# A change to a kernel

A Trainium2 kernel in Tile for eight cores. Each change is traced through the code before it is run; then its result is given, and at the end why.

## The inputs

From the reference program:

~~~python
kernel_name = 'mk_decoder_postln_d1_seqx_r8_ccca5e'
~~~

The reference program's inputs, by name, type and shape, before any split over the cores:

~~~text
x: bfloat16 [8, 128, 256]
fside_S2_0: bfloat16 [128]
ctx_2048: bfloat16 [8, 128, 256]
L0_attn_Wq: bfloat16 [256, 256]
L0_attn_bq: bfloat16 [256]
L0_attn_Bq: bfloat16 [16, 256]
L0_attn_Aq: bfloat16 [256, 16]
L0_attn_Wk: bfloat16 [256, 256]
L0_attn_bk: bfloat16 [256]
L0_attn_Bk: bfloat16 [16, 256]
L0_attn_Ak: bfloat16 [256, 16]
L0_attn_Wv: bfloat16 [256, 256]
L0_attn_bv: bfloat16 [256]
L0_attn_Bv: bfloat16 [16, 256]
L0_attn_Av: bfloat16 [256, 16]
L0_attn_Wo: bfloat16 [256, 256]
L0_attn_bo: bfloat16 [256]
L0_attn_Bo: bfloat16 [16, 256]
L0_attn_Ao: bfloat16 [256, 16]
L0_xattn_k: bfloat16 [16, 256]
L0_ffn_wg: bfloat16 [256, 8]
L0_ffn_w1: bfloat16 [8, 128, 256]
L0_ffn_w2: bfloat16 [8, 256, 128]
~~~

## The kernel

This version passes the check below.

~~~python
import concourse.bass as bass
import concourse.tile as tile
from concourse import mybir
from concourse.replica_groups import get_cc_xor_peer_info
F32 = mybir.dt.float32
BF = mybir.dt.bfloat16
ALU = mybir.AluOpType
ACTF = mybir.ActivationFunctionType
AX = mybir.AxisListType
ENG = mybir.EngineType
BIG = 1e30
EPS = 1e-5
def input_shard_spec():
    full = ("core_a", "core_b", "hbm")
    return {"x": (full, None, None), "ctx_2048": (full, None, None)}
def bcast(ap, axis, n):
    a = ap.unsqueeze(axis)
    shape = list(a.shape)
    shape[axis] = n
    return a.to_broadcast(shape)
def kernel(tc: tile.TileContext, ins: dict, outs: list) -> None:
    nc = tc.nc
    out = outs[0]
    pe, dve, act, pool, sp = nc.tensor, nc.vector, nc.scalar, nc.gpsimd, nc.sync
    with (
        tc.tile_pool(name="const", bufs=1) as cst,
        tc.tile_pool(name="ps", bufs=8, space=bass.MemoryType.PSUM) as psp,
        tc.manual_schedule(engines={ENG.PE, ENG.Activation, ENG.DVE, ENG.Pool, ENG.SP}),
    ):
        cnt = [0]
        def sb(shape, dtype=BF, name="t"):
            cnt[0] += 1
            return cst.tile(shape, dtype, name=f"{name}{cnt[0]}", tag=f"{name}{cnt[0]}")
        def ps(shape, dtype=F32):
            cnt[0] += 1
            return psp.tile(shape, dtype, name=f"ps{cnt[0]}", tag="bank")
        def flip(t):
            a = t[:]
            return bass.AP(a.tensor, a.offset + 127, [list(a.ap[0]), [128, 2], [-1, 128]])
        def halves(ap):
            return ap.rearrange("p (c l) -> p c l", c=2)
        every = sb([128, 8, 256], BF, "every")
        x_sb = sb([128, 256], BF, "x")
        W = {n: sb([128, 2, 256], BF, "W" + n) for n in "qkvo"}
        Bqk = sb([128, 256], BF, "Bqk")
        Aqk = sb([128, 2, 128], BF, "Aqk")
        AzT = sb([128, 2, 256], BF, "AzT")
        uT = sb([128, 128], BF, "uT")
        Bv = sb([128, 256], BF, "Bv")
        Bo = sb([128, 256], BF, "Bo")
        Avo = sb([128, 2, 128], BF, "Avo")
        bvo = sb([128, 2, 2], BF, "bvo")
        ident = sb([128, 128], BF, "ident")
        nident = sb([128, 128], BF, "nident")
        warm = sb([128, 512], BF, "warm")
        dve.memset(Bqk[:], 0.0)
        dve.memset(Aqk[:], 0.0)
        pool.memset(ident[:], 1.0)
        pool.affine_select(out=ident[:], in_=ident[:], pattern=[[1, 128]], compare_op=ALU.is_equal,
                           fill=0.0, base=0, channel_multiplier=-1)
        dve.memset(AzT[:], 0.0)
        dve.memset(uT[64:128, :], 1.0)
        dve.memset(warm[:], 0.0)
        dve.memset(Avo[:], 0.0)
        dve.memset(Bv[:], 0.0)
        dve.memset(Bo[:], 0.0)
        wv = lambda n: ins[f"L0_attn_W{n}"].rearrange("(c p) d -> p c d", p=128)
        aw = lambda n: ins[f"L0_attn_A{n}"].rearrange("(c p) r -> p c r", p=128)
        brow = lambda n: ins[f"L0_attn_b{n}"][:].unsqueeze(0)
        bcol = lambda n: ins[f"L0_attn_b{n}"].rearrange("(c p) -> p c", p=128)
        def twice_a(t, n):
            return Aqk[:, :, 32 * t:32 * t + 16], Aqk[:, :, 32 * t + 16:32 * t + 32]
        def dup_b(eng, t, n):
            src = ins[f"L0_attn_B{n}"][:, :]
            eng.dma_start(Bqk[32 * t:32 * t + 32, :], bass.AP(src.tensor, src.offset, [[0, 2], [256, 16], [1, 256]]))
        act.dma_start(W["q"][:], wv("q"))
        sp.dma_start(x_sb[:], ins["x"].rearrange("b s d -> (b s) d"))
        sp.dma_start(W["k"][:], wv("k"))
        dup_b(act, 0, "q")
        act.dma_start(Aqk[:, :, 0:16], aw("q"))
        dup_b(sp, 1, "k")
        pool.dma_start(Aqk[:, :, 32:48], aw("k"))
        sp.dma_start(W["v"][:], wv("v"))
        pool.dma_start(AzT[64:65, 0, :], brow("q"))
        pool.dma_start(AzT[64:65, 1, :], brow("k"))
        act.preload_act_table_set("natural_log_exp_and_others")
        sp.dma_start(Avo[:, :, 0:16], aw("v"))
        sp.dma_start(Bv[0:16, :], ins["L0_attn_Bv"][:, :])
        ctx = sb([128, 256], BF, "ctx")
        sp.dma_start(ctx[:], ins["ctx_2048"].rearrange("b s d -> (b s) d"))
        c8 = nc.dram_tensor("c8", [8, 16, 256], BF, kind="Internal")
        sp.dma_start(c8[:, :, :], ins["ctx_2048"].rearrange("b (h i) d -> (b i) h d", i=8))
        pool.dma_start(bvo[:, 0, :], bcol("v"))
        pool.dma_start(bvo[:, 1, :], bcol("o"))
        kap = ins["L0_xattn_k"][:, :]
        T = sb([128, 16, 256], BF, "T")
        kz = sb([1, 384], BF, "kz")
        pool.memset(kz[:], 0.0)
        sp.dma_start(W["o"][:], wv("o"))
        sp.dma_start(kz[:, 128:384], kap[0:1, 0:256])
        sp.dma_start(T[:, 1:8, :], bass.AP(kap.tensor, kap.offset + 129, [[1, 128], [256, 7], [1, 256]]))
        sp.dma_start(T[:, 8:16, :], bass.AP(kap.tensor, kap.offset + 129 + 256 * 7, [[1, 128], [256, 8], [1, 256]]))
        sp.dma_start(Avo[:, :, 32:48], aw("o"))
        sp.dma_start(Bo[32:48, :], ins["L0_attn_Bo"][:, :])
        kzap = kz[:]
        sp.dma_start(T[:, 0, :], bass.AP(kzap.tensor, kzap.offset + 1, [list(kzap.ap[0]), [1, 128], [1, 256]]))
        x1r = sb([128, 8, 256], BF, "x1r")
        c8ap = c8[:, :, :]
        for h2 in range(2):
            sp.dma_start(x1r[64 * h2:64 * h2 + 64].rearrange("p a l -> p (a l)"),
                         bass.AP(c8ap.tensor, c8ap.offset + 2048 * h2, [[0, 8], [4096, 8], [1, 2048]]))
        w1 = sb([128, 8, 256], BF, "w1")
        sp.dma_start(w1[:], ins["L0_ffn_w1"].rearrange("e h d -> h e d"))
        w2 = sb([128, 8, 2, 128], BF, "w2")
        sp.dma_start(w2[:], ins["L0_ffn_w2"].rearrange("e (p s) h -> p e s h", s=2))
        wg = sb([128, 2, 8], BF, "wg")
        sp.dma_start(wg[:], ins["L0_ffn_wg"].rearrange("(c p) e -> p c e", p=128))
        skip = sb([128, 1], BF, "skip")
        sp.dma_start(skip[:], ins["fside_S2_0"][:].unsqueeze(1))
        pool.memset(nident[:], -1.0)
        pool.affine_select(out=nident[:], in_=nident[:], pattern=[[1, 128]], compare_op=ALU.is_equal,
                           fill=0.0, base=0, channel_multiplier=-1)
        vones = sb([128, 16, 17], BF, "vones")
        pool.memset(vones[:], 1.0)
        emask = sb([128, 1], F32, "emask")
        omask = sb([128, 1], F32, "omask")
        nlo = sb([128, 1], F32, "nlo")
        i3 = ident[:].rearrange("p (a b d) -> p a b d", b=2, d=16)
        dve.reduce_sum(omask[:], i3[:, :, 1, :], axis=AX.XY)
        dve.reduce_sum(emask[:], i3[:, :, 0, :], axis=AX.XY)
        dve.tensor_scalar(nlo[:], omask[:], -1.0, None, ALU.mult)
        epst = sb([128, 1], F32, "eps")
        dve.memset(epst[:], EPS)
        CR = sb([128, 3, 128], BF, "CR")
        dve.memset(CR[:], -1.0 / 256)
        dve.tensor_scalar(CR[:, 1, :], ident[:], -1.0 / 256, None, ALU.add)
        CRr = [CR[:, 1:3, :].rearrange("p a b -> p (a b)"), CR[:, 0:2, :].rearrange("p a b -> p (a b)")]
        pw = ps([128, 512])
        for _ in range(5):
            pe.matmul(pw[:], warm[:, 0:128], warm[:], start=True, stop=True)
        def transposes(src, n=2):
            p = ps([128, n, 128], BF)
            for c in range(n):
                pe.transpose(p[:, c, :], src(c), ident[:])
            return p
        p = transposes(lambda c: x_sb[:, c * 128:(c + 1) * 128])
        xT = sb([128, 2, 128], BF, "xT")
        dve.tensor_copy(xT[:], p[:])
        WT = {n: sb([128, 2, 256], BF, "WT" + n) for n in "qkvo"}
        for n in "qk":
            p = ps([128, 2, 256], BF)
            for dc in range(2):
                for oc in range(2):
                    pe.transpose(p[:, dc, oc * 128:(oc + 1) * 128], W[n][:, oc, dc * 128:(dc + 1) * 128], ident[:])
            (dve.tensor_copy if n == "q" else act.copy)(WT[n][:], p[:])
        pbt = transposes(lambda c: Bqk[:, c * 128:(c + 1) * 128])
        BT = sb([128, 2, 128], BF, "BT")
        dve.tensor_copy(BT[:], pbt[:])
        for t in range(2):
            dve.tensor_copy(Aqk[:, :, 32 * t + 16:32 * t + 32], Aqk[:, :, 32 * t:32 * t + 16])
        pat_ = transposes(lambda c: Aqk[:, c, :])
        for t in range(2):
            act.mul(AzT[32 * t:32 * t + 32, t, :], pat_[32 * t:32 * t + 32].rearrange("p c o -> p (c o)"), 0.5)
        pu = ps([128, 128])
        for c in range(2):
            pe.matmul(pu[:], BT[:, c, :], xT[:, c, :], start=c == 0, stop=c == 1)
        uhi = sb([128, 128], BF, "uhi")
        dve.tensor_copy(uhi[0:64, :], pu[0:64, :])
        dve.scalar_tensor_tensor(uT[0:64, :], uhi[0:64, :], nlo[0:64, :], pu[0:64, :], ALU.mult, ALU.add)
        qT = sb([128, 2, 128], BF, "qT")
        kEO = sb([128, 2, 2, 128], BF, "kEO")
        pqk = []
        for t, n in enumerate("qk"):
            pp = ps([128, 2, 128])
            for oc in range(2):
                O = slice(oc * 128, oc * 128 + 128)
                for dc in range(2):
                    pe.matmul(pp[:, oc, :], WT[n][:, dc, O], xT[:, dc, :], start=oc == 0 and dc == 0, stop=False)
            pqk.append(pp)
        for t in range(2):
            for oc in range(2):
                O = slice(oc * 128, oc * 128 + 128)
                pe.matmul(pqk[t][:, oc, :], AzT[:, t, O], uT[:], start=False, stop=oc == 1)
        act.copy(qT[:], pqk[0][:])
        dve.tensor_scalar(kEO[:, :, 0, :], pqk[1][:], emask[:], None, ALU.mult)
        act.mul(kEO[:, :, 1, :], pqk[1][:], omask[:])
        mx = sb([128, 4, 4], BF, "mx")
        PT = sb([128, 4, 4, 128], BF, "PT")
        pS = [ps([128, 4, 128]) for _ in range(4)]
        R = [slice(32 * r, 32 * r + 32) for r in range(4)]
        for c in range(2):
            for r in range(4):
                pe.matmul(pS[r][:, 2 * c:2 * c + 2, :], qT[R[r], c, :], kEO[R[r], c, :, :], start=c == 0, stop=c == 1,
                          tile_position=(32 * r, 0))
        for r in range(4):
            dve.reduce_max(mx[:, r, :], pS[r][:], axis=AX.X)
        pST = {}
        def st(rs):
            for r in rs:
                pST[r] = ps([128, 4, 128])
            for c in range(2):
                for b in range(2):
                    for r in rs:
                        pe.matmul(pST[r][:, 2 * c + b, :], kEO[R[r], c, b, :], qT[R[r], c, :],
                                  start=c == 0 and b == 0, stop=False, tile_position=(32 * r, 0))
        def submax(r):
            for j in range(4):
                pe.matmul(pST[r][:, j, :], mx[:, r, j:j + 1].to_broadcast([128, 128]), nident[:], start=False, stop=j == 3)
        def expo(r):
            act.activation(PT[:, r, :, :], pST[r][:], ACTF.Exp, scale=0.25)
        def av(r):
            for c in range(2):
                for b in range(2):
                    j = 2 * c + b
                    pe.matmul(pa[:, r, j, :], PT[:, r, j, :], vones[:, 8 * c + 2 * r + b, :], start=j == 0, stop=j == 3)
        st((0, 1))
        patv = ps([128, 256])
        for c in range(2):
            pe.matmul(patv[:, c * 128:(c + 1) * 128], Avo[:, c, :], ident[:], start=c == 0, stop=c == 1)
        ATv = sb([128, 256], BF, "ATv")
        act.mul(ATv[:], patv[:], 0.5)
        p = ps([128, 2, 256])
        for dc in range(2):
            D = slice(dc * 128, dc * 128 + 128)
            for oc in range(2):
                pe.matmul(p[:, dc, oc * 128:(oc + 1) * 128], W["v"][:, oc, D], ident[:], start=dc == 0 and oc == 0, stop=False)
            pe.matmul(p[:, dc, :], Bv[:, D], ATv[:], start=False, stop=dc == 1)
        act.copy(WT["v"][:], p[:])
        submax(0)
        expo(0)
        pv = ps([128, 256])
        for c in range(2):
            pe.matmul(pv[:, c * 128:(c + 1) * 128], bvo[:, 0, c:c + 1].to_broadcast([128, 128]), ident[:], start=c == 0, stop=False)
        for dc in range(2):
            pe.matmul(pv[:], xT[:, dc, :], WT["v"][:, dc, :], start=False, stop=dc == 1)
        act.copy(vones[:, :, 0:16], pv[:].rearrange("p (h d) -> p h d", d=16))
        submax(1)
        expo(1)
        st((2, 3))
        pa = ps([128, 4, 4, 17])
        av(0)
        pato = ps([128, 256])
        for c in range(2):
            pe.matmul(pato[:], Avo[:, c, :], CRr[c], start=c == 0, stop=c == 1)
        ATo = sb([128, 256], BF, "ATo")
        act.mul(ATo[:], pato[:], 0.5)
        submax(2)
        expo(2)
        av(1)
        p = ps([128, 2, 256])
        for dc in range(2):
            D = slice(dc * 128, dc * 128 + 128)
            for oc in range(2):
                pe.matmul(p[:, dc, :], W["o"][:, oc, D], CRr[oc], start=dc == 0 and oc == 0, stop=False)
            pe.matmul(p[:, dc, :], Bo[:, D], ATo[:], start=False, stop=dc == 1)
        submax(3)
        expo(3)
        act.copy(WT["o"][:], p[:])
        av(2)
        po = ps([128, 256])
        for c in range(2):
            pe.matmul(po[:], xT[:, c, :], CRr[c], start=c == 0, stop=False)
        for c in range(2):
            pe.matmul(po[:], bvo[:, 1, c:c + 1].to_broadcast([128, 128]), CRr[c], start=False, stop=False)
        av(3)
        a_sb = sb([128, 2, 4, 32], BF, "a")
        rec = sb([128, 4, 4], F32, "rec")
        for r in range(4):
            dve.reciprocal(rec[:, r, :], pa[:, r, :, 16])
            dve.tensor_tensor(a_sb[:, :, r, :].rearrange("p c (b d) -> p c b d", d=16),
                              pa[:, r, :, 0:16].rearrange("p (c b) d -> p c b d", b=2),
                              bcast(rec[:, r, :].rearrange("p (c b) -> p c b", b=2), 3, 16), ALU.mult)
        p = transposes(lambda c: a_sb[:, c].rearrange("p r e -> p (r e)"))
        aT = sb([128, 2, 128], BF, "aT")
        dve.tensor_copy(aT[:, 0, :], p[:, 0, :])
        act.copy(aT[:, 1, :], p[:, 1, :])
        for c in range(2):
            pe.matmul(po[:], aT[:, c, :], WT["o"][:, c, :], start=False, stop=c == 1)
        ctxr = sb([128, 256], BF, "ctxr")
        pool.tensor_copy(flip(ctxr), halves(ctx[:]))
        p = transposes(lambda c: ctxr[:, c * 128:(c + 1) * 128])
        cT = sb([128, 2, 128], BF, "cT")
        act.copy(cT[:], p[:])
        crep = sb([128, 2, 16, 8, 8], BF, "crep")
        Rwp = sb([128, 8, 128], BF, "Rwp")
        pool.memset(Rwp[:], 0.0)
        pool.memset(every[:], 0.0)
        for c in range(2):
            pool.tensor_copy(crep[:, c].rearrange("p h j i -> p (h j) i"), bcast(cT[:, c, :], 2, 8))
        for hs in (slice(0, 8), slice(8, 16)):
            pool.affine_select(out=T[:, hs, 0:128], in_=T[:, hs, 0:128], pattern=[[0, 8], [1, 128]],
                               compare_op=ALU.is_ge, fill=0.0, base=-127, channel_multiplier=1)
        gsum = sb([128, 16], F32, "gsum")
        dve.reduce_sum(gsum[:], ident[:].rearrange("p (a b) -> p a b", b=8), axis=AX.X)
        pairm = sb([128, 8], F32, "pairm")
        dve.tensor_tensor(pairm[:], gsum[:, 0:8], gsum[:, 8:16], ALU.add)
        m16 = sb([128, 2, 8], F32, "m16")
        dve.reduce_sum(m16[:], ident[:].rearrange("p (a b i) -> p a i b", a=2, i=8), axis=AX.X)
        sel = sb([128, 2, 8, 8], F32, "sel")
        dve.tensor_copy(sel[:], bcast(m16[:], 2, 8))
        G = sb([128, 16, 8], BF, "G")
        dve.tensor_copy(G[:], bcast(gsum[:], 2, 8))
        CRp = sb([128, 2, 256], BF, "CRp")
        dve.memset(CRp[:], -1.0 / 256)
        for s in range(2):
            dve.tensor_scalar(CRp[:, s, :].rearrange("p (a b) -> p a b", b=2)[:, :, s], ident[:], -1.0 / 256, None, ALU.add)
        z1 = sb([128, 256], BF, "z1")
        po2 = halves(po[:])
        zf = flip(z1)
        dve.tensor_copy(zf[:, 0, :], po2[:, 0, :])
        act.copy(zf[:, 1, :], po2[:, 1, :])
        def rstd(p, bias, name):
            junk = sb([128, 256], BF, name + "j")
            ss = sb([128, 1], F32, name + "s")
            act.activation(junk[:], p, ACTF.Square, accum_out=ss[:])
            lv = sb([128, 1], F32, name + "l")
            act.activation(lv[:], ss[:], ACTF.Ln, scale=1.0 / 256, bias=bias)
            rs = sb([128, 1], F32, name + "r")
            act.activation(rs[:], lv[:], ACTF.Exp, scale=-0.5)
            return rs
        rs1 = rstd(po[:], epst[:], "ln1")
        vT = ps([128, 2, 128], BF)
        for c in range(2):
            pe.transpose(vT[:, c, :], z1[:, c * 128:(c + 1) * 128], ident[:])
        KV = sb([128, 2, 16, 8, 8], BF, "KV")
        for hh in range(2):
            for c in range(2):
                for h2 in range(2):
                    h = 8 * h2 + 4 * hh
                    dve.tensor_tensor(KV[:, c, h:h + 4], crep[:, c, h:h + 4],
                                      bcast(vT[:, c, 8 * h:8 * h + 32].rearrange("p (h i) -> p h i", i=8), 2, 8), ALU.mult)
        y1 = sb([128, 256], BF, "y1")
        act.mul(y1[:], po[:], rs1[:])
        rm = sb([128, 8], F32, "rm")
        act.mul(rm[:], pairm[:], rs1[:])
        prr = ps([128, 8])
        pe.matmul(prr[:], sel[:].rearrange("p a j i -> p (a j i)"), rm[:], start=True, stop=True)
        sk = sb([128, 256], BF, "sk")
        pool.tensor_tensor(sk[:], z1[:], ctxr[:], ALU.mult)
        skrs = sb([128, 1], F32, "skrs")
        pool.tensor_tensor(skrs[:], rs1[:], skip[:], ALU.mult)
        Gs = sb([128, 128], BF, "Gs")
        act.mul(Gs[:], G[:].rearrange("p a b -> p (a b)"), skrs[:])
        Z = sb([128, 8, 256], BF, "Z")
        px = ps([128, 256])
        py = {}
        def conv(g):
            py[g] = ps([128, 2, 256])
            for u in range(2):
                for h2 in range(2):
                    h = 8 * h2 + 2 * g + u
                    O = slice(64 * h2, 64 * h2 + 64)
                    kv = lambda c: KV[:, c, h].rearrange("p j i -> p (j i)")
                    pe.matmul(py[g][O, u, :], kv(0), T[:, h, :], start=u == 0, stop=False, tile_position=(0, 64 * h2))
                    pe.matmul(py[g][O, u, 128:256], kv(1), T[:, h, 0:128], start=False, stop=u == 1, tile_position=(0, 64 * h2))
        def gatez(g):
            S = slice(2 * g, 2 * g + 2)
            if g % 2 == 0:
                dve.tensor_tensor(Z[:, S, :], py[g][:], x1r[:, S, :], ALU.mult)
            else:
                yb = sb([128, 2, 256], BF, "yb")
                act.copy(yb[:], py[g][:])
                dve.tensor_tensor(Z[:, S, :], yb[:], x1r[:, S, :], ALU.mult)
        def isum(g):
            for u in range(2):
                pr = 2 * g + u
                pe.matmul(px[:], Rwp[:, pr, :], Z[:, pr, :], start=False, stop=pr == 7)
        conv(0)
        conv(1)
        a = Rwp[:]
        dve.tensor_tensor(bass.AP(a.tensor, a.offset, [list(a.ap[0]), [136, 8], [64, 2], [1, 8]]),
                          bcast(gsum[:].rearrange("p (a j) -> p a j", j=8), 1, 8),
                          bcast(bcast(prr[:], 2, 2), 3, 8), ALU.mult)
        gatez(0)
        gatez(1)
        pe.matmul(px[:], ident[:], y1[:], start=True, stop=False)
        pg = ps([128, 256])
        pe.matmul(pg[:], Gs[:], sk[:], start=True, stop=True)
        sg = sb([128, 256], BF, "sg")
        act.copy(sg[:], pg[:])
        sks = sb([128, 256], BF, "sks")
        pool.tensor_tensor(sks[:], sg[:], ctxr[:], ALU.mult)
        conv(2)
        isum(0)
        conv(3)
        gatez(2)
        gatez(3)
        isum(1)
        w1T = sb([128, 2, 8, 128], BF, "w1T")
        w2T = sb([128, 8, 256], BF, "w2T")
        for g in range(4):
            p = ps([128, 2, 2, 128], BF)
            for u in range(2):
                for dc in range(2):
                    pe.transpose(p[:, dc, u, :], w1[:, 2 * g + u, dc * 128:(dc + 1) * 128], ident[:])
            act.copy(w1T[:, :, 2 * g:2 * g + 2, :], p[:])
        pe.matmul(halves(px[:]), ident[:], flip(sks), start=False, stop=False)
        isum(2)
        isum(3)
        for g in range(4):
            p = ps([128, 2, 256])
            for u in range(2):
                for s in range(2):
                    pe.matmul(p[:, u, :], w2[:, 2 * g + u, s, :], CRp[:, s, :], start=u == 0 and s == 0, stop=u == 1 and s == 1)
            act.copy(w2T[:, 2 * g:2 * g + 2, :], p[:])
        st2 = sb([128, 6], F32, "st2")
        dve.bn_stats(st2[:], px[:])
        mv = sb([128, 2], F32, "mv")
        dve.bn_aggr(mv[:], st2[:])
        z2 = sb([128, 256], BF, "z2")
        pz = ps([128, 2, 128], BF)
        for c in range(2):
            C = slice(c * 128, c * 128 + 128)
            dve.tensor_scalar(z2[:, C], px[:, C], mv[:, 0:1], None, ALU.subtract)
            pe.transpose(pz[:, c, :], z2[:, C], ident[:])
        eps3 = sb([128, 1], F32, "eps3")
        pool.tensor_scalar(eps3[:], mv[:, 1:2], EPS, EPS, ALU.add, ALU.mult)
        z2T = sb([128, 2, 128], BF, "z2T")
        dve.tensor_copy(z2T[:], pz[:])
        pgate = ps([128, 8])
        for dc in range(2):
            pe.matmul(pgate[:], z2T[:, dc, :], wg[:, dc, :], start=dc == 0, stop=dc == 1)
        m8 = sb([128, 8], F32, "m8")
        dve.max(m8[:], pgate[:])
        dve.memset(m8[:, 4:8], 3.0e38)
        g2 = sb([128, 8], F32, "g2")
        dve.match_replace(g2[:], m8[:], pgate[:], -3.0e38)
        neg = sb([128, 8], BF, "neg")
        dve.tensor_scalar(neg[:], g2[:], -3.0e38, -BIG, ALU.not_equal, ALU.mult)
        hT = sb([128, 8, 128], BF, "hT")
        ph = [ps([128, 4, 128]) for _ in range(2)]
        for g in range(2):
            for u in range(4):
                for dc in range(2):
                    pe.matmul(ph[g][:, u, :], w1T[:, dc, 4 * g + u, :], z2T[:, dc, :], start=u == 0 and dc == 0, stop=False)
        pf = ps([128, 256])
        pe.matmul(pf[:], ident[:], z2[:], start=True, stop=False)
        for g in range(2):
            for u in range(4):
                e = 4 * g + u
                pe.matmul(ph[g][:, u, :], neg[:, e:e + 1].to_broadcast([128, 128]), ident[:], start=False, stop=u == 3)
        for g in range(2):
            for v in range(2):
                e = 4 * g + 2 * v
                if g == 0:
                    act.activation(hT[:, e:e + 2, :], ph[g][:, 2 * v:2 * v + 2, :], ACTF.Relu)
                else:
                    dve.tensor_scalar(hT[:, e:e + 2, :], ph[g][:, 2 * v:2 * v + 2, :], 0.0, None, ALU.max)
        order = [0, 1, 4, 5, 2, 3, 6, 7]
        for e in order:
            pe.matmul(pf[:], hT[:, e, :], w2T[:, e, :], start=False, stop=e == order[-1])
        y3 = sb([128, 256], BF, "y3")
        with tc.collective(replica_groups=[list(range(8))], shared_outs=[every[:]], sems=1) as cc:
            rs3 = rstd(pf[:], eps3[:], "ln3")
            dve.tensor_scalar(y3[:, 0:128], pf[:, 0:128], rs3[:], None, ALU.mult)
            act.mul(y3[:, 128:256], pf[:, 128:256], rs3[:])
            (recv,) = cc.sems
            for arm in tc.SwitchCoreId([ENG.Pool], n=128):
                rank = arm.logical % 8
                peer = get_cc_xor_peer_info(arm.logical, rank)
                cc.remote_dma(every[:, rank, :], y3[:], remote_sem=recv, pid=peer.peer_pid,
                              routing_id=peer.peer_routing_id, dma_engine_mask=peer.peer_dma_mask)
                if rank == 0:
                    total = 0
                    for r in range(8):
                        total += bin(get_cc_xor_peer_info(arm.logical + r, r).peer_dma_mask).count("1")
                    cc.wait_inc(recv, total, acquire=[every[:]])
        sp.dma_start(out[:, :, :].rearrange("b s d -> s b d"), every[:])
~~~

## The check

Each version is built for the chip and then run in the instruction-level simulator with its race detector on. The run must end, and the outputs must be finite and agree with the reference within bounds. A version can fail by a data race, a semaphore race, a deadlock, NaN or inf, wrong values, a read of memory that it has not written, or a refusal by the build. The simulator fills memory that was never written with NaN and refuses most reads of bytes that still belong to an earlier tile. Tile gives a tile its slot at its first write; tiles of one tag take their slots in the order in which the code first writes them, while other ready work may be reordered; a deadlock over slots is found when the kernel is built. The race detector takes semaphore waits and drains, with what follows from them, as order. Queue order serves between TensorE's matmuls and transposes, except in the row-tile case below; on another engine it does not order a compute instruction's write after an earlier compute instruction's read, whatever the distance. It also counts as data races, when nothing orders them, two engines on one PSUM bank and 32-partition quadrant, reads included; two matmuls from different row tiles of one tiling mode into one bank and quadrant; and two Pool instructions in which different Q7 cores both read or both write the same 16 partitions, the cores being counted from each operand's start partition. A wait on an engine's compute instruction covers its earlier compute instructions. Most reads of SBUF or PSUM bytes last written under another tensor's name are refused, padding included.

## Change 1, to the kernel above

~~~diff
--- before.py
+++ after.py
@@ -48,60 +48,60 @@
         uT = sb([128, 128], BF, "uT")
         Bv = sb([128, 256], BF, "Bv")
         Bo = sb([128, 256], BF, "Bo")
-        Avo = sb([128, 2, 128], BF, "Avo")
+        Av = sb([128, 2, 128], BF, "Av")
+        Ao = sb([128, 2, 128], BF, "Ao")
         bvo = sb([128, 2, 2], BF, "bvo")
         ident = sb([128, 128], BF, "ident")
         nident = sb([128, 128], BF, "nident")
-        warm = sb([128, 512], BF, "warm")
+        warm = sb([128, 256], BF, "warm")
+        dve.memset(warm[:], 0.0)
         dve.memset(Bqk[:], 0.0)
-        dve.memset(Aqk[:], 0.0)
         pool.memset(ident[:], 1.0)
         pool.affine_select(out=ident[:], in_=ident[:], pattern=[[1, 128]], compare_op=ALU.is_equal,
                            fill=0.0, base=0, channel_multiplier=-1)
+        dve.memset(Aqk[:], 0.0)
         dve.memset(AzT[:], 0.0)
         dve.memset(uT[64:128, :], 1.0)
-        dve.memset(warm[:], 0.0)
-        dve.memset(Avo[:], 0.0)
+        dve.memset(Av[:], 0.0)
         dve.memset(Bv[:], 0.0)
+        dve.memset(Ao[:], 0.0)
         dve.memset(Bo[:], 0.0)
         wv = lambda n: ins[f"L0_attn_W{n}"].rearrange("(c p) d -> p c d", p=128)
         aw = lambda n: ins[f"L0_attn_A{n}"].rearrange("(c p) r -> p c r", p=128)
         brow = lambda n: ins[f"L0_attn_b{n}"][:].unsqueeze(0)
         bcol = lambda n: ins[f"L0_attn_b{n}"].rearrange("(c p) -> p c", p=128)
-        def twice_a(t, n):
-            return Aqk[:, :, 32 * t:32 * t + 16], Aqk[:, :, 32 * t + 16:32 * t + 32]
         def dup_b(eng, t, n):
             src = ins[f"L0_attn_B{n}"][:, :]
             eng.dma_start(Bqk[32 * t:32 * t + 32, :], bass.AP(src.tensor, src.offset, [[0, 2], [256, 16], [1, 256]]))
         act.dma_start(W["q"][:], wv("q"))
         sp.dma_start(x_sb[:], ins["x"].rearrange("b s d -> (b s) d"))
+        dup_b(sp, 1, "k")
+        dup_b(act, 0, "q")
+        pool.dma_start(Aqk[:, :, 32:48], aw("k"))
         sp.dma_start(W["k"][:], wv("k"))
-        dup_b(act, 0, "q")
-        act.dma_start(Aqk[:, :, 0:16], aw("q"))
-        dup_b(sp, 1, "k")
-        pool.dma_start(Aqk[:, :, 32:48], aw("k"))
-        sp.dma_start(W["v"][:], wv("v"))
+        sp.dma_start(Aqk[:, :, 0:16], aw("q"))
+        act.dma_start(W["v"][:], wv("v"))
         pool.dma_start(AzT[64:65, 0, :], brow("q"))
         pool.dma_start(AzT[64:65, 1, :], brow("k"))
         act.preload_act_table_set("natural_log_exp_and_others")
-        sp.dma_start(Avo[:, :, 0:16], aw("v"))
-        sp.dma_start(Bv[0:16, :], ins["L0_attn_Bv"][:, :])
         ctx = sb([128, 256], BF, "ctx")
         sp.dma_start(ctx[:], ins["ctx_2048"].rearrange("b s d -> (b s) d"))
+        pool.dma_start(Av[:, :, 0:16], aw("v"))
+        pool.dma_start(Bv[0:16, :], ins["L0_attn_Bv"][:, :])
+        pool.dma_start(bvo[:, 0, :], bcol("v"))
+        pool.dma_start(bvo[:, 1, :], bcol("o"))
+        sp.dma_start(W["o"][:], wv("o"))
+        sp.dma_start(Ao[:, :, 32:48], aw("o"))
+        sp.dma_start(Bo[32:48, :], ins["L0_attn_Bo"][:, :])
         c8 = nc.dram_tensor("c8", [8, 16, 256], BF, kind="Internal")
         sp.dma_start(c8[:, :, :], ins["ctx_2048"].rearrange("b (h i) d -> (b i) h d", i=8))
-        pool.dma_start(bvo[:, 0, :], bcol("v"))
-        pool.dma_start(bvo[:, 1, :], bcol("o"))
         kap = ins["L0_xattn_k"][:, :]
         T = sb([128, 16, 256], BF, "T")
         kz = sb([1, 384], BF, "kz")
         pool.memset(kz[:], 0.0)
-        sp.dma_start(W["o"][:], wv("o"))
         sp.dma_start(kz[:, 128:384], kap[0:1, 0:256])
         sp.dma_start(T[:, 1:8, :], bass.AP(kap.tensor, kap.offset + 129, [[1, 128], [256, 7], [1, 256]]))
         sp.dma_start(T[:, 8:16, :], bass.AP(kap.tensor, kap.offset + 129 + 256 * 7, [[1, 128], [256, 8], [1, 256]]))
-        sp.dma_start(Avo[:, :, 32:48], aw("o"))
-        sp.dma_start(Bo[32:48, :], ins["L0_attn_Bo"][:, :])
         kzap = kz[:]
         sp.dma_start(T[:, 0, :], bass.AP(kzap.tensor, kzap.offset + 1, [list(kzap.ap[0]), [1, 128], [1, 256]]))
         x1r = sb([128, 8, 256], BF, "x1r")
@@ -120,24 +120,25 @@
         pool.memset(nident[:], -1.0)
         pool.affine_select(out=nident[:], in_=nident[:], pattern=[[1, 128]], compare_op=ALU.is_equal,
                            fill=0.0, base=0, channel_multiplier=-1)
+        ctxr = sb([128, 256], BF, "ctxr")
+        pool.tensor_copy(flip(ctxr), halves(ctx[:]))
         vones = sb([128, 16, 17], BF, "vones")
         pool.memset(vones[:], 1.0)
-        emask = sb([128, 1], F32, "emask")
-        omask = sb([128, 1], F32, "omask")
+        eo = sb([128, 2], F32, "eo")
+        dve.reduce_sum(eo[:], ident[:].rearrange("p (a b d) -> p b a d", b=2, d=16), axis=AX.XY)
         nlo = sb([128, 1], F32, "nlo")
-        i3 = ident[:].rearrange("p (a b d) -> p a b d", b=2, d=16)
-        dve.reduce_sum(omask[:], i3[:, :, 1, :], axis=AX.XY)
-        dve.reduce_sum(emask[:], i3[:, :, 0, :], axis=AX.XY)
-        dve.tensor_scalar(nlo[:], omask[:], -1.0, None, ALU.mult)
+        dve.tensor_scalar(nlo[:], eo[:, 1:2], -1.0, None, ALU.mult)
         epst = sb([128, 1], F32, "eps")
         dve.memset(epst[:], EPS)
         CR = sb([128, 3, 128], BF, "CR")
-        dve.memset(CR[:], -1.0 / 256)
-        dve.tensor_scalar(CR[:, 1, :], ident[:], -1.0 / 256, None, ALU.add)
+        for j in range(3):
+            dve.tensor_scalar(CR[:, j, :], ident[:], float(j == 1), -1.0 / 256, ALU.mult, ALU.add)
         CRr = [CR[:, 1:3, :].rearrange("p a b -> p (a b)"), CR[:, 0:2, :].rearrange("p a b -> p (a b)")]
-        pw = ps([128, 512])
-        for _ in range(5):
-            pe.matmul(pw[:], warm[:, 0:128], warm[:], start=True, stop=True)
+        def warmup(n, w=128):
+            pw = ps([128, 256])
+            for _ in range(n):
+                pe.matmul(pw[:, 0:w], warm[:, 0:128], warm[:, 0:w], start=True, stop=True)
+        warmup(9, 256)
         def transposes(src, n=2):
             p = ps([128, n, 128], BF)
             for c in range(n):
@@ -147,43 +148,78 @@
         xT = sb([128, 2, 128], BF, "xT")
         dve.tensor_copy(xT[:], p[:])
         WT = {n: sb([128, 2, 256], BF, "WT" + n) for n in "qkvo"}
-        for n in "qk":
+        def wtrans(n, evac):
             p = ps([128, 2, 256], BF)
             for dc in range(2):
                 for oc in range(2):
                     pe.transpose(p[:, dc, oc * 128:(oc + 1) * 128], W[n][:, oc, dc * 128:(dc + 1) * 128], ident[:])
-            (dve.tensor_copy if n == "q" else act.copy)(WT[n][:], p[:])
+            evac(WT[n][:], p[:])
+        def dup(t):
+            dve.tensor_copy(Aqk[:, :, 32 * t + 16:32 * t + 32], Aqk[:, :, 32 * t:32 * t + 16])
+        warmup(2)
+        wtrans("q", dve.tensor_copy)
+        dup(1)
+        warmup(2)
         pbt = transposes(lambda c: Bqk[:, c * 128:(c + 1) * 128])
         BT = sb([128, 2, 128], BF, "BT")
         dve.tensor_copy(BT[:], pbt[:])
-        for t in range(2):
-            dve.tensor_copy(Aqk[:, :, 32 * t + 16:32 * t + 32], Aqk[:, :, 32 * t:32 * t + 16])
+        dup(0)
+        wtrans("k", act.copy)
+        pu = ps([128, 128])
+        for c in range(2):
+            pe.matmul(pu[:], BT[:, c, :], xT[:, c, :], start=c == 0, stop=c == 1)
         pat_ = transposes(lambda c: Aqk[:, c, :])
         for t in range(2):
             act.mul(AzT[32 * t:32 * t + 32, t, :], pat_[32 * t:32 * t + 32].rearrange("p c o -> p (c o)"), 0.5)
-        pu = ps([128, 128])
-        for c in range(2):
-            pe.matmul(pu[:], BT[:, c, :], xT[:, c, :], start=c == 0, stop=c == 1)
         uhi = sb([128, 128], BF, "uhi")
         dve.tensor_copy(uhi[0:64, :], pu[0:64, :])
         dve.scalar_tensor_tensor(uT[0:64, :], uhi[0:64, :], nlo[0:64, :], pu[0:64, :], ALU.mult, ALU.add)
         qT = sb([128, 2, 128], BF, "qT")
         kEO = sb([128, 2, 2, 128], BF, "kEO")
-        pqk = []
+        pq = ps([128, 2, 128])
+        pk = [ps([128, 128]), ps([128, 128])]
+        dst = {"q": [pq[:, 0, :], pq[:, 1, :]], "k": [pk[0][:], pk[1][:]]}
+        ids = [ident[:], ident[:]]
+        def lora_t(A, rhs):
+            p = ps([128, 256])
+            for c in range(2):
+                pe.matmul(p[:] if rhs is CRr else p[:, c * 128:(c + 1) * 128], A[:, c, :], rhs[c], start=c == 0, stop=c == 1)
+            AT = sb([128, 256], BF, "AT")
+            act.mul(AT[:], p[:], 0.5)
+            return AT
+        def merged(n, B, AT, rhs):
+            p = ps([128, 2, 256])
+            for dc in range(2):
+                D = slice(dc * 128, dc * 128 + 128)
+                for oc in range(2):
+                    pe.matmul(p[:, dc, :] if rhs is CRr else p[:, dc, oc * 128:(oc + 1) * 128], W[n][:, oc, D], rhs[oc],
+                              start=dc == 0 and oc == 0, stop=False)
+                pe.matmul(p[:, dc, :], B[:, D], AT[:], start=False, stop=dc == 1)
+            act.copy(WT[n][:], p[:])
         for t, n in enumerate("qk"):
-            pp = ps([128, 2, 128])
             for oc in range(2):
                 O = slice(oc * 128, oc * 128 + 128)
                 for dc in range(2):
-                    pe.matmul(pp[:, oc, :], WT[n][:, dc, O], xT[:, dc, :], start=oc == 0 and dc == 0, stop=False)
-            pqk.append(pp)
-        for t in range(2):
+                    pe.matmul(dst[n][oc], WT[n][:, dc, O], xT[:, dc, :], start=dc == 0 and (oc == 0 or n == "k"), stop=False)
+        p = transposes(lambda c: ctxr[:, c * 128:(c + 1) * 128])
+        cT = sb([128, 2, 128], BF, "cT")
+        dve.tensor_copy(cT[:], p[:])
+        crep = sb([128, 2, 16, 8, 8], BF, "crep")
+        for c in range(2):
+            pool.tensor_copy(crep[:, c].rearrange("p h j i -> p (h j) i"), bcast(cT[:, c, :], 2, 8))
+        for hs in (slice(1, 8), slice(8, 16)):
+            pool.affine_select(out=T[:, hs, 0:128], in_=T[:, hs, 0:128], pattern=[[0, hs.stop - hs.start], [1, 128]],
+                               compare_op=ALU.is_ge, fill=0.0, base=-127, channel_multiplier=1)
+        for t, n in enumerate("qk"):
             for oc in range(2):
                 O = slice(oc * 128, oc * 128 + 128)
-                pe.matmul(pqk[t][:, oc, :], AzT[:, t, O], uT[:], start=False, stop=oc == 1)
-        act.copy(qT[:], pqk[0][:])
-        dve.tensor_scalar(kEO[:, :, 0, :], pqk[1][:], emask[:], None, ALU.mult)
-        act.mul(kEO[:, :, 1, :], pqk[1][:], omask[:])
+                pe.matmul(dst[n][oc], AzT[:, t, O], uT[:], start=False, stop=oc == 1 or n == "k")
+        act.copy(qT[:], pq[:])
+        dve.tensor_tensor(kEO[:, 0], bcast(pk[0][:], 1, 2), bcast(eo[:], 2, 128), ALU.mult)
+        for b in range(2):
+            act.mul(kEO[:, 1, b, :], pk[1][:], eo[:, b:b + 1])
+        ATv = lora_t(Av, ids)
+        warmup(4)
         mx = sb([128, 4, 4], BF, "mx")
         PT = sb([128, 4, 4, 128], BF, "PT")
         pS = [ps([128, 4, 128]) for _ in range(4)]
@@ -212,20 +248,9 @@
             for c in range(2):
                 for b in range(2):
                     j = 2 * c + b
-                    pe.matmul(pa[:, r, j, :], PT[:, r, j, :], vones[:, 8 * c + 2 * r + b, :], start=j == 0, stop=j == 3)
+                    pe.matmul(pa[:, r, j, :] if r < 3 else pa3[:, 0, j, :], PT[:, r, j, :], vones[:, 8 * c + 2 * r + b, :], start=j == 0, stop=j == 3)
         st((0, 1))
-        patv = ps([128, 256])
-        for c in range(2):
-            pe.matmul(patv[:, c * 128:(c + 1) * 128], Avo[:, c, :], ident[:], start=c == 0, stop=c == 1)
-        ATv = sb([128, 256], BF, "ATv")
-        act.mul(ATv[:], patv[:], 0.5)
-        p = ps([128, 2, 256])
-        for dc in range(2):
-            D = slice(dc * 128, dc * 128 + 128)
-            for oc in range(2):
-                pe.matmul(p[:, dc, oc * 128:(oc + 1) * 128], W["v"][:, oc, D], ident[:], start=dc == 0 and oc == 0, stop=False)
-            pe.matmul(p[:, dc, :], Bv[:, D], ATv[:], start=False, stop=dc == 1)
-        act.copy(WT["v"][:], p[:])
+        merged("v", Bv, ATv, ids)
         submax(0)
         expo(0)
         pv = ps([128, 256])
@@ -233,63 +258,27 @@
             pe.matmul(pv[:, c * 128:(c + 1) * 128], bvo[:, 0, c:c + 1].to_broadcast([128, 128]), ident[:], start=c == 0, stop=False)
         for dc in range(2):
             pe.matmul(pv[:], xT[:, dc, :], WT["v"][:, dc, :], start=False, stop=dc == 1)
+        submax(1)
         act.copy(vones[:, :, 0:16], pv[:].rearrange("p (h d) -> p h d", d=16))
-        submax(1)
         expo(1)
         st((2, 3))
-        pa = ps([128, 4, 4, 17])
-        av(0)
-        pato = ps([128, 256])
-        for c in range(2):
-            pe.matmul(pato[:], Avo[:, c, :], CRr[c], start=c == 0, stop=c == 1)
-        ATo = sb([128, 256], BF, "ATo")
-        act.mul(ATo[:], pato[:], 0.5)
         submax(2)
         expo(2)
+        pa = ps([128, 3, 4, 17])
+        av(0)
         av(1)
-        p = ps([128, 2, 256])
-        for dc in range(2):
-            D = slice(dc * 128, dc * 128 + 128)
-            for oc in range(2):
-                pe.matmul(p[:, dc, :], W["o"][:, oc, D], CRr[oc], start=dc == 0 and oc == 0, stop=False)
-            pe.matmul(p[:, dc, :], Bo[:, D], ATo[:], start=False, stop=dc == 1)
+        ATo = lora_t(Ao, CRr)
         submax(3)
         expo(3)
-        act.copy(WT["o"][:], p[:])
         av(2)
+        merged("o", Bo, ATo, CRr)
         po = ps([128, 256])
         for c in range(2):
             pe.matmul(po[:], xT[:, c, :], CRr[c], start=c == 0, stop=False)
         for c in range(2):
             pe.matmul(po[:], bvo[:, 1, c:c + 1].to_broadcast([128, 128]), CRr[c], start=False, stop=False)
-        av(3)
-        a_sb = sb([128, 2, 4, 32], BF, "a")
-        rec = sb([128, 4, 4], F32, "rec")
-        for r in range(4):
-            dve.reciprocal(rec[:, r, :], pa[:, r, :, 16])
-            dve.tensor_tensor(a_sb[:, :, r, :].rearrange("p c (b d) -> p c b d", d=16),
-                              pa[:, r, :, 0:16].rearrange("p (c b) d -> p c b d", b=2),
-                              bcast(rec[:, r, :].rearrange("p (c b) -> p c b", b=2), 3, 16), ALU.mult)
-        p = transposes(lambda c: a_sb[:, c].rearrange("p r e -> p (r e)"))
-        aT = sb([128, 2, 128], BF, "aT")
-        dve.tensor_copy(aT[:, 0, :], p[:, 0, :])
-        act.copy(aT[:, 1, :], p[:, 1, :])
-        for c in range(2):
-            pe.matmul(po[:], aT[:, c, :], WT["o"][:, c, :], start=False, stop=c == 1)
-        ctxr = sb([128, 256], BF, "ctxr")
-        pool.tensor_copy(flip(ctxr), halves(ctx[:]))
-        p = transposes(lambda c: ctxr[:, c * 128:(c + 1) * 128])
-        cT = sb([128, 2, 128], BF, "cT")
-        act.copy(cT[:], p[:])
-        crep = sb([128, 2, 16, 8, 8], BF, "crep")
         Rwp = sb([128, 8, 128], BF, "Rwp")
-        pool.memset(Rwp[:], 0.0)
-        pool.memset(every[:], 0.0)
-        for c in range(2):
-            pool.tensor_copy(crep[:, c].rearrange("p h j i -> p (h j) i"), bcast(cT[:, c, :], 2, 8))
-        for hs in (slice(0, 8), slice(8, 16)):
-            pool.affine_select(out=T[:, hs, 0:128], in_=T[:, hs, 0:128], pattern=[[0, 8], [1, 128]],
-                               compare_op=ALU.is_ge, fill=0.0, base=-127, channel_multiplier=1)
+        dve.memset(Rwp[:], 0.0)
         gsum = sb([128, 16], F32, "gsum")
         dve.reduce_sum(gsum[:], ident[:].rearrange("p (a b) -> p a b", b=8), axis=AX.X)
         pairm = sb([128, 8], F32, "pairm")
@@ -301,14 +290,49 @@
         G = sb([128, 16, 8], BF, "G")
         dve.tensor_copy(G[:], bcast(gsum[:], 2, 8))
         CRp = sb([128, 2, 256], BF, "CRp")
-        dve.memset(CRp[:], -1.0 / 256)
+        for s in range(2):
+            dve.tensor_scalar(CRp[:, s, :], warm[:], 0.0, -1.0 / 256, ALU.mult, ALU.add)
         for s in range(2):
             dve.tensor_scalar(CRp[:, s, :].rearrange("p (a b) -> p a b", b=2)[:, :, s], ident[:], -1.0 / 256, None, ALU.add)
+        a_sb = sb([128, 2, 4, 32], BF, "a")
+        def normalise(pa, r0, n):
+            rec = sb([128, n, 4], F32, "rec")
+            dve.reciprocal(rec[:], pa[:, :, :, 16])
+            for r in range(n):
+                dve.tensor_tensor(a_sb[:, :, r0 + r, :].rearrange("p c (b d) -> p c b d", d=16),
+                                  pa[:, r, :, 0:16].rearrange("p (c b) d -> p c b d", b=2),
+                                  bcast(rec[:, r, :].rearrange("p (c b) -> p c b", b=2), 3, 16), ALU.mult)
+        normalise(pa, 0, 3)
+        pa3 = ps([128, 1, 4, 17])
+        av(3)
+        w1T = sb([128, 2, 8, 128], BF, "w1T")
+        w2T = sb([128, 8, 256], BF, "w2T")
+        def w1trans(g):
+            p = ps([128, 2, 2, 128], BF)
+            for u in range(2):
+                for dc in range(2):
+                    pe.transpose(p[:, dc, u, :], w1[:, 2 * g + u, dc * 128:(dc + 1) * 128], ident[:])
+            act.copy(w1T[:, :, 2 * g:2 * g + 2, :], p[:])
+        def w2mm(g):
+            p = ps([128, 2, 256])
+            for u in range(2):
+                for s in range(2):
+                    pe.matmul(p[:, u, :], w2[:, 2 * g + u, s, :], CRp[:, s, :], start=u == 0 and s == 0, stop=u == 1 and s == 1)
+            return p
+        def w2evac(g, p):
+            act.copy(w2T[:, 2 * g:2 * g + 2, :], p[:])
+        normalise(pa3, 3, 1)
+        w1trans(0)
+        w1trans(1)
+        p = transposes(lambda c: a_sb[:, c].rearrange("p r e -> p (r e)"))
+        aT = sb([128, 2, 128], BF, "aT")
+        dve.tensor_copy(aT[:], p[:])
+        w1trans(2)
+        for c in range(2):
+            pe.matmul(po[:], aT[:, c, :], WT["o"][:, c, :], start=False, stop=c == 1)
+        w1trans(3)
         z1 = sb([128, 256], BF, "z1")
-        po2 = halves(po[:])
-        zf = flip(z1)
-        dve.tensor_copy(zf[:, 0, :], po2[:, 0, :])
-        act.copy(zf[:, 1, :], po2[:, 1, :])
+        dve.tensor_copy(flip(z1), halves(po[:]))
         def rstd(p, bias, name):
             junk = sb([128, 256], BF, name + "j")
             ss = sb([128, 1], F32, name + "s")
@@ -325,16 +349,15 @@
         KV = sb([128, 2, 16, 8, 8], BF, "KV")
         for hh in range(2):
             for c in range(2):
-                for h2 in range(2):
-                    h = 8 * h2 + 4 * hh
-                    dve.tensor_tensor(KV[:, c, h:h + 4], crep[:, c, h:h + 4],
-                                      bcast(vT[:, c, 8 * h:8 * h + 32].rearrange("p (h i) -> p h i", i=8), 2, 8), ALU.mult)
+                v = lambda t: t.rearrange("p (a h) j i -> p a h j i", a=2)[:, :, 4 * hh:4 * hh + 4]
+                dve.tensor_tensor(v(KV[:, c]), v(crep[:, c]), v(bcast(vT[:, c, :].rearrange("p (h i) -> p h i", i=8), 2, 8)),
+                                  ALU.mult)
+        pw2 = {0: w2mm(0), 1: w2mm(1)}
+        rm = sb([128, 8], F32, "rm")
+        act.mul(rm[:], pairm[:], rs1[:])
         y1 = sb([128, 256], BF, "y1")
         act.mul(y1[:], po[:], rs1[:])
-        rm = sb([128, 8], F32, "rm")
-        act.mul(rm[:], pairm[:], rs1[:])
         prr = ps([128, 8])
-        pe.matmul(prr[:], sel[:].rearrange("p a j i -> p (a j i)"), rm[:], start=True, stop=True)
         sk = sb([128, 256], BF, "sk")
         pool.tensor_tensor(sk[:], z1[:], ctxr[:], ALU.mult)
         skrs = sb([128, 1], F32, "skrs")
@@ -366,12 +389,13 @@
                 pr = 2 * g + u
                 pe.matmul(px[:], Rwp[:, pr, :], Z[:, pr, :], start=False, stop=pr == 7)
         conv(0)
+        pe.matmul(prr[:], sel[:].rearrange("p a j i -> p (a j i)"), rm[:], start=True, stop=True)
         conv(1)
         a = Rwp[:]
+        gatez(0)
         dve.tensor_tensor(bass.AP(a.tensor, a.offset, [list(a.ap[0]), [136, 8], [64, 2], [1, 8]]),
                           bcast(gsum[:].rearrange("p (a j) -> p a j", j=8), 1, 8),
                           bcast(bcast(prr[:], 2, 2), 3, 8), ALU.mult)
-        gatez(0)
         gatez(1)
         pe.matmul(px[:], ident[:], y1[:], start=True, stop=False)
         pg = ps([128, 256])
@@ -380,38 +404,32 @@
         act.copy(sg[:], pg[:])
         sks = sb([128, 256], BF, "sks")
         pool.tensor_tensor(sks[:], sg[:], ctxr[:], ALU.mult)
+        pool.memset(every[:], 0.0)
+        w2evac(0, pw2[0])
         conv(2)
+        conv(3)
         isum(0)
-        conv(3)
         gatez(2)
         gatez(3)
+        w2evac(1, pw2[1])
         isum(1)
-        w1T = sb([128, 2, 8, 128], BF, "w1T")
-        w2T = sb([128, 8, 256], BF, "w2T")
-        for g in range(4):
-            p = ps([128, 2, 2, 128], BF)
-            for u in range(2):
-                for dc in range(2):
-                    pe.transpose(p[:, dc, u, :], w1[:, 2 * g + u, dc * 128:(dc + 1) * 128], ident[:])
-            act.copy(w1T[:, :, 2 * g:2 * g + 2, :], p[:])
+        pw2[2] = w2mm(2)
         pe.matmul(halves(px[:]), ident[:], flip(sks), start=False, stop=False)
         isum(2)
+        pw2[3] = w2mm(3)
         isum(3)
-        for g in range(4):
-            p = ps([128, 2, 256])
-            for u in range(2):
-                for s in range(2):
-                    pe.matmul(p[:, u, :], w2[:, 2 * g + u, s, :], CRp[:, s, :], start=u == 0 and s == 0, stop=u == 1 and s == 1)
-            act.copy(w2T[:, 2 * g:2 * g + 2, :], p[:])
+        w2evac(2, pw2[2])
+        w2evac(3, pw2[3])
+        warmup(8)
         st2 = sb([128, 6], F32, "st2")
         dve.bn_stats(st2[:], px[:])
         mv = sb([128, 2], F32, "mv")
         dve.bn_aggr(mv[:], st2[:])
         z2 = sb([128, 256], BF, "z2")
         pz = ps([128, 2, 128], BF)
+        dve.tensor_scalar(z2[:], px[:], mv[:, 0:1], None, ALU.subtract)
         for c in range(2):
             C = slice(c * 128, c * 128 + 128)
-            dve.tensor_scalar(z2[:, C], px[:, C], mv[:, 0:1], None, ALU.subtract)
             pe.transpose(pz[:, c, :], z2[:, C], ident[:])
         eps3 = sb([128, 1], F32, "eps3")
         pool.tensor_scalar(eps3[:], mv[:, 1:2], EPS, EPS, ALU.add, ALU.mult)
@@ -452,17 +470,19 @@
         y3 = sb([128, 256], BF, "y3")
         with tc.collective(replica_groups=[list(range(8))], shared_outs=[every[:]], sems=1) as cc:
             rs3 = rstd(pf[:], eps3[:], "ln3")
-            dve.tensor_scalar(y3[:, 0:128], pf[:, 0:128], rs3[:], None, ALU.mult)
-            act.mul(y3[:, 128:256], pf[:, 128:256], rs3[:])
+            act.mul(y3[:], pf[:], rs3[:])
+            sp.dma_start(out[0, :, :], y3[:])
             (recv,) = cc.sems
             for arm in tc.SwitchCoreId([ENG.Pool], n=128):
                 rank = arm.logical % 8
-                peer = get_cc_xor_peer_info(arm.logical, rank)
-                cc.remote_dma(every[:, rank, :], y3[:], remote_sem=recv, pid=peer.peer_pid,
-                              routing_id=peer.peer_routing_id, dma_engine_mask=peer.peer_dma_mask)
-                if rank == 0:
+                if rank:
+                    peer = get_cc_xor_peer_info(arm.logical, rank)
+                    cc.remote_dma(every[:, rank, :], y3[:], remote_sem=recv, pid=peer.peer_pid,
+                                  routing_id=peer.peer_routing_id, dma_engine_mask=peer.peer_dma_mask)
+                else:
+                    cc.wait_entry_barrier(synchronizes=[every[:]])
                     total = 0
-                    for r in range(8):
+                    for r in range(1, 8):
                         total += bin(get_cc_xor_peer_info(arm.logical + r, r).peer_dma_mask).count("1")
                     cc.wait_inc(recv, total, acquire=[every[:]])
-        sp.dma_start(out[:, :, :].rearrange("b s d -> s b d"), every[:])
+        sp.dma_start(out[1:8, :, :].rearrange("b s d -> s b d"), every[:, 1:8, :])
~~~

### Trace

1. The diff in order, without judgement.
 - `Avo` splits into `Av` and `Ao`. `warm` shrinks to [128,256]. The DVE memsets are reordered.
 - DMAs move between the SP, ACT and Pool queues. `twice_a` goes.
 - `ctxr` is built early on Pool. `emask`/`omask` become `eo` [128,2]. `CR` is written by three `tensor_scalar`.
 - `warmup`, `wtrans`, `dup`, `lora_t` and `merged` appear. `pqk` becomes `pq`, `pk[0]`, `pk[1]`.
 - `cT`, `crep` and the masking of `T` move up. The first mask slice becomes `slice(1, 8)`.
 - `pa` becomes [128,3,4,17] plus `pa3`. `normalise` batches the reciprocals. The `Rwp` memset goes to DVE, and `CRp` is filled from `warm`.
 - `w1trans`, `w2mm` and `w2evac` spread the FFN preparation. `z1` becomes one copy.
 - The `KV` loop loses its `h2` level.
 - `rm`, `prr`, `gatez` and the `every` memset move. `z2` becomes one instruction.
 - The collective drops the self-send, adds `wait_entry_barrier`, and splits the output DMA.

2. `Av`/`Ao`: does every read byte have a writer? Both are memset whole. DMA then fills `Av[:, :, 0:16]` and `Ao[:, :, 32:48]`, and `Bv` rows 0 to 15 and `Bo` rows 32 to 47 match those columns. `Aqk` is memset before `dup`, and `dup(1)` and `dup(0)` each copy 16 columns already loaded. Closed by the memsets.

3. Is head 0 of `T` left unmasked? `T[p,0,l]` reads `kz[1+p+l]`, and `kz[0:128]` is zero. For p=0, l=0 the index is 1, so zero; for p+l=126 it is 127, still zero; for p+l=127 it is 128, the first real value. The removed select kept exactly p+l-127 >= 0. The zeros of `kz` do the same job.

4. `eo`: the view `"p b a d"` reduced over XY gives [128,2], column 0 for b=0 (the former `emask`) and column 1 for `omask`. `kEO[:, 0]` is [128,2,128], with `bcast(pk[0][:], 1, 2)` and `bcast(eo[:], 2, 128)` of the same shape and only one PSUM input. ACT writes `kEO[:, 1, b, :]`. For `k`, each own bank starts at dc=0; for `q`, the single start at oc=0 clears the bank, so oc=1 overwrites. Values agree.

5. `CR`: j=0 and j=2 give -1/256, and j=1 gives ident-1/256, as before. `CRp` from `warm*0 - 1/256` needs `warm` finite and 256 wide; it is a zero memset of that width. Closed.

6. PSUM slots: can eight banks run out? At `px` the tiles still awaiting a program-earlier-or-later reader are `pw2[0]`, `pw2[1]`, `px`, then `pg`; `py[0]` and `prr` were read on DVE before, and `py[1]` on ACT. At `conv(3)` the live ones are `pw2[1]`, `px`, `py[2]`, `py[3]`. Earlier, four `pS` plus two `pST` make six at most, with the `pS` readers already issued. Every release depends only on lines printed earlier, so no slot cycle appears.

7. `av(3)` goes to `pa3`, first written after `normalise(pa, 0, 3)`. `rec` is [128,n,4] and matches `pa[:, :, :, 16]`; r0+r covers 0,1,2 and then 3, so `a_sb` is complete before its transposes. `pa` keeps sequential groups per r, each finished before the next start clears the bits.

8. The `KV` loop. The old body used `KV[:, c, h:h + 4]`, free dims (4,8,8), and a `vT` operand of free steps 8, 0, 1: three dims. The new `v` rearranges `"p (a h) j i -> p a h j i"` with a=2 and slices four of the h values. Trip hh=0, c=0: `KV[:, 0]` has steps a=512, h=64, j=8, i=1 with counts 2,4,8,8; h, j and i merge to one run of 256, leaving two dims. `crep` is alike.
 The third operand is `v(bcast(vT...))`: steps a=64, h=8, j=0, i=1 with counts 2,4,8,8. Does anything merge? i into j: needs j step 8, has 0. j into h: needs h step 0, has 8. h into a: needs a step 32, has 64. None merges, so four free dims remain. The last trip, hh=1, c=1, changes only the offset.

9. Can a VectorE tensor-tensor carry four? The Trainium skill (DVE scalar operands and state) names its layout `s3s3d3_tt`, three 3-D patterns. Does the partition count as one of the three? The skill's SBUF page says the partitions come from dim 0 through a single channel count and the step/count pairs hold the later dims, so three free dims are the room. That fits the other `dve.tensor_tensor` calls: `a_sb` uses (c,b,d), and the `Rwp` write uses `[136, 8], [64, 2], [1, 8]`. The `vT` operand is one dim over. No printed line splits the instruction.

10. `z1` in one copy: flipped steps 128 and -1, two free dims, legal. `z2` likewise. The moved `prr` matmul precedes its DVE reader.

11. Collective: `total` sums r=1..7, matching the seven senders to rank 0. `every` is memset on Pool before the block and is named in `shared_outs`. `out[0]` comes from local `y3` and `out[1:8]` from `every[:, 1:8, :]`, which are disjoint. The inside of `wait_entry_barrier` is not printed; nothing visible conflicts.

12. Weighing: order, banks, values and slots hold on the printed lines. The one fault is static: the merged `KV` multiply needs a four-dim free pattern on an instruction whose layout has three, on all four trips. It would be met at the build, before any run. The remaining doubt is whether a lowering not shown splits the operand. The forecast is a refusal by the build.

Verdict before the run: the build refuses it (chance of passing: 23 in 100).

### Result

The version passed the check.

## Why change 1 passed

A near version read memory that it had not written, or went out of bounds:

~~~text
concourse.bass_interp.WorkerFailure: Worker process crashed during simulation: 1 (exit code 1), 2 (exit code 1), 3 (exit code 1), 4 (exit code 1), 5 (exit code 1), 6 (exit code 1), 7 (exit code 1), 8 (exit code 1)
Worker 1 raised RuntimeError: Attempt to read data for sbuf tensor Ao14_115 (id: 19) accessed memory that's partially uninitialized
(The other workers' errors are in this exception's `raised`, and on stderr.)
~~~

From that version to this one (the hunks that bear on the fault; 12 others are left out):

~~~diff
--- before.py
+++ after.py
@@ -65,4 +65,6 @@
         dve.memset(Av[:], 0.0)
         dve.memset(Bv[:], 0.0)
+        dve.memset(Ao[:], 0.0)
+        dve.memset(Bo[:], 0.0)
         wv = lambda n: ins[f"L0_attn_W{n}"].rearrange("(c p) d -> p c d", p=128)
         aw = lambda n: ins[f"L0_attn_A{n}"].rearrange("(c p) r -> p c r", p=128)
@@ -90,4 +92,6 @@
         pool.dma_start(bvo[:, 1, :], bcol("o"))
         sp.dma_start(W["o"][:], wv("o"))
+        sp.dma_start(Ao[:, :, 32:48], aw("o"))
+        sp.dma_start(Bo[32:48, :], ins["L0_attn_Bo"][:, :])
         c8 = nc.dram_tensor("c8", [8, 16, 256], BF, kind="Internal")
         sp.dma_start(c8[:, :, :], ins["ctx_2048"].rearrange("b (h i) d -> (b i) h d", i=8))
@@ -99,6 +103,4 @@
         sp.dma_start(T[:, 1:8, :], bass.AP(kap.tensor, kap.offset + 129, [[1, 128], [256, 7], [1, 256]]))
         sp.dma_start(T[:, 8:16, :], bass.AP(kap.tensor, kap.offset + 129 + 256 * 7, [[1, 128], [256, 8], [1, 256]]))
-        sp.dma_start(Ao[:, :, 32:48], aw("o"))
-        sp.dma_start(Bo[32:48, :], ins["L0_attn_Bo"][:, :])
         kzap = kz[:]
         sp.dma_start(T[:, 0, :], bass.AP(kzap.tensor, kzap.offset + 1, [list(kzap.ap[0]), [1, 128], [1, 256]]))
~~~

The split of `Avo` is the easiest place to break. In the old kernel one `dve.memset(Avo[:], 0.0)` covered both the "v" columns and the "o" columns. After the split each tile needs its own fill, because `sp.dma_start(Ao[:, :, 32:48], aw("o"))` writes 16 of the 128 columns of each half, while `lora_t` reads all of `A[:, c, :]`. `dve.memset(Ao[:], 0.0)` supplies the rest.

The near version lacked that line and `dve.memset(Bo[:], 0.0)`. Its only printed writer of `Ao` was the same 16-column DMA, placed later on the SP queue. The message names `Ao14_115` as "partially uninitialized", which fits the first reader, likely the matmul in `lora_t(Ao, CRr)`. Moving the DMA does not widen what it writes, so the memset hunk is what cures the message. `Bo` would have been the next such read, since `merged` takes all 128 partitions of `B[:, D]` and the DMA fills only partitions 32 to 47 (not run).

The deciding rule comes from the check and the message: for most reads of SBUF or PSUM, this matmul's included, every byte read must have been written under that tensor's name. The zeros also carry the values: unused rows of `ATo` meet zero rows of `Bo`.

On a chip. No chip run of this version is shown, and a pass in the simulator leaves that open.

The trace in hindsight. Step 9 went wrong: "the step/count pairs hold the later dims, so three free dims are the room." Step 8's count of four free dims for the `vT` operand is right, but the limit was inferred from the layout `s3s3d3_tt`. The Trainium skill glosses that layout as three 3-D patterns, only to say that it has no immediates, and does not say every tensor-tensor must use it. Step 12 rests on the same limit when it calls the multiply "the one fault", so it is false too. Its SBUF page speaks of a 4-D tensor layout and keeps partitions in a separate channel count, so four step/count pairs were possible on the text cited. The run shows the operand is accepted; by which encoding is not shown.

Step 6 is incomplete: it omits `po` and `vT`, which `rstd`, `y1` and the `KV` products read shortly before, and its peak of six ignores the warmup and `lora_t` tiles. Its conclusion stands, since the build found no cycle.

Step 2 closed the real risk correctly for `Av` and `Ao`, which it calls memset whole; it does not say outright that `Bv` and `Bo` are filled whole too, though the printed memsets do so. The unprinted inside of `wait_entry_barrier`, noted in step 11, caused no failure in the run.

To carry over. When one zero-filled tile is split in two, check that each new tile has its own full fill wherever a DMA writes only some columns and a matmul reads them all. Do not forecast a build refusal from a layout's name when a skill page also describes a wider layout.
